# A change to a kernel

A Trainium2 kernel in raw Bass. Each change is traced through the code before it is run; then its result is given, and at the end why.

## The inputs

From the reference program:

~~~python
kernel_name = 'mk_macaron_d1_jaxref_r8_b66e17'
~~~

The reference program's inputs, by name, type and shape:

~~~text
L0_attn_x: float32 [4, 512, 128]
L0_attn_ln1_g: float32 [128]
L0_attn_ln1_b: float32 [128]
L0_attn_wq: float32 [128, 128]
L0_attn_wk: float32 [128, 128]
L0_attn_wv: float32 [128, 128]
L0_attn_wo: float32 [128, 128]
L0_attn_ln2_g: float32 [128]
L0_attn_ln2_b: float32 [128]
L0_attn_w1: float32 [128, 512]
L0_attn_w2: float32 [512, 128]
L0_ffn_router_W: float32 [128, 8]
L0_ffn_router_b: float32 [8]
L0_ffn_W1: float32 [8, 128, 512]
L0_ffn_b1: float32 [8, 512]
L0_ffn_W2: float32 [8, 512, 128]
L0_ffn_b2: float32 [8, 128]
~~~

## The kernel

This version passes the check below. Parts that the changes do not touch are left out, as marked.

~~~python
import numpy as np
import concourse.bass as bass
from concourse import mybir
from contextlib import ExitStack
P = 128
D = 128
B = 4
S = 512
TOK = B * S
T = TOK // P
GT = S // P
NG = T // GT
NE = 8
# ... lines 14 to 19 left out
NT = (TOK + NE * (P - 1)) // P
NV = NG * NE
TPE = TOK // P
TPE_BITS = TPE.bit_length() - 1
UPTO = [(S * (g + 1) + NE * (P - 1)) // P for g in range(NG)]
BACK = {17: (0, 1), 18: (2, 3), 20: (4, 5), 21: (6, 7)}
PARTS = 2
NV1 = PARTS * NE
SURE = (TOK - S - NE * (P - 1) + P - 1) // P
CODES = NE * TPE + 1
MEAN_AT, RSTD_AT, TOK_AT, LG_AT = D, D + 1, D + 2, D + 4
PW = LG_AT + NE
FILL = CODES * P * PW // P
UNROLL = 8
RING = 4
FIRST = 3
# ... lines 36 to 42 stand in the diff
EPS = 1e-5
MAGIC = 1.5 * 2.0 ** 23
W1_AT, B1_AT, B2_AT, W2_AT, EW = 0, F, F + FC, F + FC + D, F + FC + D + FC * D
CW = W2_AT
def bc(ap, shape):
    return ap.broadcast_to(list(shape))
def macaron_kernel(nc, x_d, g1_d, b1_d, wq_d, wk_d, wv_d, wo_d, g2_d, b2_d, w1_d, w2_d,
                   rw_d, rb_d, ew1_d, eb1_d, ew2_d, eb2_d, out_d):
    f32, bf16, f16 = mybir.dt.float32, mybir.dt.bfloat16, mybir.dt.float16
# ... lines 52 to 58 left out
    row_scr = nc.dram_tensor("row_scratch", [CODES * P, PW], f32, kind="Internal").ap()
# ... lines 60 to 63 left out
    with ctx:
        def sb(name, shape, dt=f32):
            return ctx.enter_context(nc.sbuf_tensor(name, shape, dt))
        def sem(name):
            return ctx.enter_context(nc.semaphore(name))
# ... lines 69 to 93 left out
        ident = sb("ident", [P, P])
        ones_bf = sb("ones_bf", [P, P], bf16)
        before = sb("before", [P, P], bf16)
        bmask = sb("bmask", [P, H, DH])
        hmask = sb("hmask", [P, H])
        prefer = sb("prefer", [P, NE])
        rowid = sb("rowid", [P, P], f16)
        tileid = sb("tileid", [P, NT])
        token1 = sb("token1", [P, T])
        mhalf = sb("mhalf", [P, GT, 2])
        sel_end = sb("sel_end", [NV, NG, NE])
# ... lines 105 to 111 stand in the diff
        lg = sb("lg", [P, T, NE])
        lmax = sb("lmax", [P, T])
        ex = sb("ex", [P, T, NE])
        key = sb("key", [P, T, NE])
        kmax = sb("kmax", [P, T])
        oh = sb("oh", [P, T, NE], bf16)
        psum_e = sb("psum_e", [P, T])
        gate = sb("gate", [P, T])
        eid = sb("eid", [P, NT], i32)
        codei = sb("codei", [P, NT], i32)
        v3 = sb("v3", [P, T, NE])
        pos = sb("pos", [P, T])
        qf = sb("qf", [P, T])
        rf = sb("rf", [P, T])
        inq = sb("inq", [P, T, NT], f16)
# ... lines 127 to 135 stand in the diff
        inr = sb("inr", [P, T, P], f16)
        off_row = sb("off_row", [P, ROWS_BY_ACT, P], f16)
        minus_token1 = sb("minus_token1", [P, T])
        srcu = sb("srcu", [P, NT], u32)
        Xg = sb("Xg", [P, UNROLL, D])
        ewc_own = sb("ewc_own", [P, UNROLL, CW])
        xT = sb("xT", [D, RING, P])
        hT = sb("hT", [P, RING, F])
        ysb = sb("ysb", [P, NT, D])
        Yg = xnT
        pay = sb("pay", [P, T, PW])
# ... lines 147 to 153 stand in the diff
        sum1 = sb("sum1", [P, NT])
        gate1 = sb("gate1", [P, NT])
        h1 = sb("h1", [P, 2, GT, D])
        h1T = sb("h1T", [D, 2, S])
        eqrq = sb("eqrq", [D, 2, 2, S])
        eq, rq = eqrq[:, 0, :, :], eqrq[:, 1, :, :]
        Xp = eqrq[:, :, :, :].rearrange("p a b s -> p (a b s)")[:, 0:UNROLL * PW].rearrange("p (u w) -> p u w", w=PW)
        phiq = sb("phiq", [D, 2, S])
# ... lines 162 to 173 left out
        bank = [ctx.enter_context(nc.psum_tensor(f"bank{i}", [P, 512], f32)) for i in range(8)]
# ... lines 175 to 177 left out
        whole_ready = sem("whole_ready")
# ... lines 179 to 181 left out
        const_ready = sem("const_ready")
        pool_chain = sem("pool_chain")
        dve_chain = sem("dve_chain")
# ... lines 185 to 199 left out
        oh_ready = sem("oh_ready")
        rank_ps = sem("rank_ps")
        eid_ready = sem("eid_ready")
        inq_ready = sem("inq_ready")
        sums_ready = sem("sums_ready")
        hits_ps = sem("hits_ps")
        hits_ready = sem("hits_ready")
        counts_ps = sem("counts_ps")
        tcol_ready = sem("tcol_ready")
# ... lines 209 to 215 stand in the diff
        off_ready = sem("off_ready")
        inr_by_act = sem("inr_by_act")
        inr_by_pool = sem("inr_by_pool")
        experts_loaded = sem("experts_loaded")
        src_ps = sem("src_ps")
        src_ready = sem("src_ready")
        g_in = [sem(f"g_in{u}") for u in range(UNROLL)]
        ewc_in = [sem(f"ewc_in{u}") for u in range(UNROLL)]
# ... lines 224 to 273 left out
        pay_ready = sem("pay_ready")
# ... lines 275 to 278 left out
        codes_ready = sem("codes_ready")
# ... lines 280 to 286 left out
        def picks(m, g=NG - 1):
            return m * len(PICKS[0]) + 1 + [first + n > g for first, n in PICKS[m]].index(True)
# ... lines 289 to 303 left out
        def expert_of(code):
            return within(within(code - (code >> (TPE_BITS + 3)), NE * TPE - 1) >> TPE_BITS, NE - 1)
        def load_rows(eng, t, code):
            eng.dma_start(Xp[:, t.ahead, :], row_scr_v[bass.ds(code, 1), :, :].squeeze(0)).then_inc(xp_in[t.ahead], 16)
# ... lines 308 to 327 left out
        def _(sp):
            for g in range(NG):
                sp.dma_start(x[:, g * GT:(g + 1) * GT, :], x_v[:, g, :, :]).then_inc(x_in[g], 16)
            sp.dma_start(rb[:, :], rb_d.unsqueeze(0).broadcast_to([P, NE])).then_inc(rb_in, 16)
            sp.dma_start(eb1r[:, :], eb1_d.rearrange("e (c p) -> (e c) p", p=P)).then_inc(eb_in, 16)
            sp.dma_start(ew[:, :, B2_AT:W2_AT], eb2_d.unsqueeze(0).broadcast_to([P, NE, D])).then_inc(ew_in, 16)
# ... lines 334 to 343 left out
            sp.wait_ge(whole_ready, 1)
            codes = load_list(sp, codei[0:1, 0:NT], NE * TPE - 1)
# ... lines 346 to 365 left out
            sp.wait_ge(codes_ready, 1)
            codes = load_list(sp, lists[0:1, 0:NT], CODES - 1)
            sp.wait_ge(b2_halved, 1)
            sp.wait_ge(experts_loaded, 1)
# ... lines 370 to 386 left out
        def _(pool):
            chain = [0]
            def link(ins):
                chain[0] += 1
                ins.then_inc(pool_chain, 1)
                pool.wait_ge(pool_chain, chain[0])
            g = nc.gpsimd
            g.memset(ident[:, :], 0.0).then_inc(pool_chain, 1)
            g.memset(ones_bf[:, :], 1.0).then_inc(pool_chain, 1)
            g.memset(bmask[:, :, :], 1.0).then_inc(pool_chain, 1)
            g.memset(hmask[:, :], 1.0).then_inc(pool_chain, 1)
            g.memset(before[:, :], 1.0).then_inc(pool_chain, 1)
            g.memset(avg[:, :], 1.0 / D).then_inc(pool_chain, 1)
            g.memset(sel_end[:, :, :], 1.0).then_inc(pool_chain, 1)
            g.memset(sel_gap[:, :, :], 1.0).then_inc(pool_chain, 1)
            g.memset(sel_step[:, :, :], 0.0).then_inc(pool_chain, 1)
            g.memset(add_step[:, 0:1], 0.0).then_inc(pool_chain, 1)
# ... lines 404 to 410 stand in the diff
                            pattern=[[-1, P]], channel_multiplier=1).then_inc(const_ready, 1)
            g.iota(prefer[:, :], [[-1, NE]], base=NE, channel_multiplier=0,
                   allow_small_or_imprecise_dtypes=True).then_inc(const_ready, 1)
            g.affine_select(out=before[:, :], in_=before[:, :], compare_op=ALU.is_gt, fill=0.0, base=0,
                            pattern=[[1, P]], channel_multiplier=-1).then_inc(const_ready, 1)
            def where(t, op, base, pattern, p, fill):
                return g.affine_select(out=t, in_=t, compare_op=op, fill=fill, base=base, pattern=pattern,
                                       channel_multiplier=p)
            last_e = add_step[:, 1:2]
            def end_selectors():
                g.iota(ecapb[:, :, :], [[0, GT], [TOK, NE]], base=0, channel_multiplier=0,
                       allow_small_or_imprecise_dtypes=True).then_inc(const_ready, 1)
                link(where(sel_end[:, :, :], ALU.is_ge, -NE * (NG - 1), [[NE, NG], [0, NE]], 1, 0.0))
                link(where(sel_end[:, :, :], ALU.is_ge, NE * (NG + 1) - 1, [[-NE, NG], [0, NE]], -1, 0.0))
                link(where(sel_gap[:, :, :], ALU.is_ge, -NE * (NG - 1) - 1, [[NE, NG], [-1, NE]], 1, 0.0))
                link(where(sel_gap[:, :, :], ALU.is_ge, NE * NG, [[-NE, NG], [1, NE]], -1, 0.0))
                g.tensor_tensor(out=sel_end[:, :, :], in0=sel_end[:, :, :], in1=sel_gap[:, :, :], op=ALU.subtract
                                ).then_inc(const_ready, 1)
            def step_selectors():
                link(where(sel_step[:, :, :], ALU.not_equal, -NE * (NG - 1), [[NE, NG], [-1, NE]], 1, -1.0))
                link(where(sel_step[:, :, 0:NE - 1], ALU.not_equal, -NE * NG - 1, [[NE, NG], [-1, NE - 1]], 1, 1.0))
                where(sel_step[:, :, NE - 1:NE], ALU.not_equal, -NE * (NG - 1), [[NE, NG], [0, 1]], 1, 1.0
                      ).then_inc(const_ready, 1)
            def first_rstd(n):
                ts = slice(n * GT, (n + 1) * GT)
                pool.wait_ge(stats_ready, n + 1)
                link(g.tensor_scalar(vin[:, n % 2, :, 0:1], mv[:, ts, 1:2], 1.0, EPS, ALU.mult, ALU.add))
                g.tensor_tensor(out=rstd[:, ts, 0:1], in0=vin[:, n % 2, :, 0:1], in1=mhalf[:, :, 0:1], op=ALU.pow
                                ).then_inc(rstd_ready, 1)
            def normaliser(at):
# ... lines 441 to 444 left out
                g.tensor_scalar(vin[:, a, :, 0:1], v, 1.0, EPS, ALU.mult, ALU.add).then_inc(pool_chain, 1)
                chain[0] += 1
                if kind == "m1":
                    pool.wait_ge(pool_chain, chain[0])
                    g.tensor_tensor(out=v, in0=vin[:, a, :, 0:1], in1=mhalf[:, :, 0:1], op=ALU.pow).then_inc(rstd_ready, 1)
                    return
                if kind == "l":
                    g.tensor_scalar(nmean[:, a, :, :], mv[:, ts, 0:1], -1.0, None, ALU.mult).then_inc(pool_chain, 1)
                    chain[0] += 1
                    pool.wait_ge(pool_chain, chain[0])
                    link(g.tensor_tensor(out=rstd[:, ts, 0:1], in0=vin[:, a, :, 0:1], in1=mhalf[:, :, 0:1], op=ALU.pow))
                    g.tensor_tensor(out=shift[:, ts, 0:1], in0=rstd[:, ts, 0:1], in1=nmean[:, a, :, :],
                                    op=ALU.mult).then_inc(rstd_ready, 1)
                    return
                pool.wait_ge(pool_chain, chain[0])
# ... lines 460 to 462 left out
            pool.wait_ge(const_ready, 2)
# ... lines 464 to 466 left out
            for i in range(NG):
                at = where(last_e, ALU.not_equal, -(NE * (i + 1) - 1), [[0, 1]], 1, -float(TPE * (NE - 1)))
                if i + 1 < NG:
                    link(at)
            at.then_inc(const_ready, 1)
            g.iota(rowid[:, :], [[1, P]], base=0, channel_multiplier=0,
                   allow_small_or_imprecise_dtypes=True).then_inc(const_ready, 1)
            g.iota(tileid[:, :], [[1, NT]], base=0, channel_multiplier=0,
                   allow_small_or_imprecise_dtypes=True).then_inc(const_ready, 1)
            g.iota(token1[:, :].rearrange("p (b j) -> p b j", j=GT), [[S, NG], [1, GT]], base=1, channel_multiplier=GT,
                   allow_small_or_imprecise_dtypes=True).then_inc(const_ready, 1)
            g.iota(minus_token1[:, :].rearrange("p (b j) -> p b j", j=GT), [[-S, NG], [-1, GT]], base=-1,
                   channel_multiplier=-GT, allow_small_or_imprecise_dtypes=True).then_inc(const_ready, 1)
            for t in range(POOL_ROWS * GT, (POOL_ROWS + 1) * GT):
                last = g.tensor_scalar(xn[:, t, :], x[:, t, :], mv[:, t, 0:1], rstd[:, t, 0:1], ALU.subtract, ALU.mult)
            last.then_inc(xn_by_pool, 1)
            pool.wait_ge(rf_ready, 1)
            for t in range(T - ROWS_BY_ACT - ROWS_BY_POOL, T - ROWS_BY_ACT):
                g.tensor_scalar(inr[:, t, :], rowid[:, :], rf[:, t:t + 1], token1[:, t:t + 1], ALU.is_equal, ALU.mult
                                ).then_inc(inr_by_pool, 1)
            for m_, pat in ((bmask[:, :, :], [[-DH, H], [0, DH]]), (hmask[:, :], [[-DH, H]])):
                link(g.affine_select(out=m_, in_=m_, compare_op=ALU.is_ge, fill=0.0, base=0,
# ... lines 489 to 495 stand in the diff
            g.memset(vx[:, :, :, D:D + 1], 1.0).then_inc(ones_ready, 1)
            def move_rows():
                def gather(k):
                    if k >= UNROLL:
                        pool.wait_ge(xg_T, k - UNROLL + 1)
                    g.indirect_dma_start(out=Xg[:, k % UNROLL, :], out_offset=None, in_=xn_scr,
                                         in_offset=bass.IndirectOffsetOnAxis(ap=srcu[:, k:k + 1], axis=0)
                                         ).then_inc(g_in[k % UNROLL], 16)
# ... lines 504 to 518 left out
            def first_rows(b):
                pool.wait_ge(a_ready, b + 1)
                pool.wait_ge(h1T_ps, b - 1)
                for t in range(b * GT, (b + 1) * GT):
                    last = g.tensor_scalar(h1[:, b % 2, t % GT, :], x[:, t, :], rstd[:, t, 1:2], shift[:, t, 1:2],
                                           ALU.mult, ALU.add)
                last.then_inc(h1_by_pool, 1)
            def second_rows(b):
# ... lines 527 to 531 left out
                for t in range(b * GT, (b + 1) * GT):
                    last = g.tensor_scalar(h1[:, b % 2, t % GT, :], xi[:, t, :], rstd[:, t, 0:1], shift[:, t, 0:1],
                                           ALU.mult, ALU.add)
                last.then_inc(h2_by_pool, 1)
            def residuals(b):
# ... lines 537 to 540 left out
                g.tensor_tensor(out=xi[:, b * GT:(b + 1) * GT, :], in0=xi[:, b * GT:(b + 1) * GT, :],
                                in1=x[:, b * GT:(b + 1) * GT, :], op=ALU.add).then_inc(res_ready, 1)
# ... lines 543 to 560 left out
            g.tensor_scalar(gb[:, 2:4], gb[:, 2:4], 10.0, None, ALU.mult).then_inc(gb_ready, 1)
            g.tensor_scalar(ew[:, :, B1_AT:W2_AT], ew[:, :, B1_AT:W2_AT], 0.5, None, ALU.mult).then_inc(b2_halved, 1)
# ... lines 563 to 584 left out
        def _(act):
# ... lines 586 to 594 left out
            def exponentials():
                act.wait_ge(lg_ready, picks(0))
# ... lines 597 to 633 left out
            def row_hits():
                act.wait_ge(const_ready, 12)
# ... lines 636 to 739 left out
            lookup(2, range(2, FC))
            lookup(3, range(2))
            take_xn(1, 1)
            lookup(3, range(2, FC))
            take_xn(1, 2)
            take_last_xn()
            nc.scalar.preload_act_table(ACT.Exp)
            act.wait_ge(codes_ready, 1)
# ... lines 748 to 753 stand in the diff
        @block.tensor
        def _(pe):
            mm = nc.tensor.matmul
            def keep_warm(n):
                for _ in range(n):
                    mm(bank[2][:, :], ones_bf[:, :], bc(ones_bf[:, :].unsqueeze(1), [P, 4, P]), start=True, stop=True)
            pe.wait_ge(const_ready, 2)
            keep_warm(5)
            def turn_xn(m, g):
# ... lines 763 to 769 left out
                for j in range(GT):
                    t = g * GT + j
                    last = nc.tensor.transpose(bank[xn_bank(m, g)][:, j * P:(j + 1) * P],
                                               pay[:, t, 0:D] if m else x[:, t, :], ident[:, :])
                last.then_inc(xnT_ps, 1)
            def turn_last(j):
# ... lines 776 to 778 left out
                turned = nc.tensor.transpose(bank[0 if j < 2 else 4][:, j * P:(j + 1) * P],
                                             pay[:, T - GT + j, 0:D], ident[:, :])
                if j % 2 == 1:
                    turned.then_inc(xnT_ps, 1)
            def logits_last(n):
# ... lines 784 to 786 left out
                for j in range(2 * n, 2 * n + 2):
                    last = mm(bank[5][:, j * NE:(j + 1) * NE], xnT[:, T - GT + j, :], rwc[:, :], start=True, stop=True)
                if n == 1:
                    last.then_inc(logits_ps, 1)
            def logits(m, g):
                pe.wait_ge(xnT_ready, m * NG + g + 1)
                pe.wait_ge(rwc_ready, 1)
                if m == 1 and g >= 1:
                    pe.wait_ge(pos_ready, g)
                at = 0 if m else g % 2 * GT
                for j in range(GT):
                    last = mm(bank[logits_bank(m, g)][:, (at + j) * NE:(at + j + 1) * NE], xnT[:, g * GT + j, :], rwc[:, :], start=True, stop=True)
# ... lines 799 to 808 stand in the diff
                   start=True, stop=False, skip_group_check=True)
# ... lines 810 to 839 stand in the diff
                    pe.wait_ge(ohsum_ready, b)
                    mm(R, ones_bf[:, :], bc(ohsum[:, :].unsqueeze(1), [P, GT, NE]), start=False, stop=False,
                       skip_group_check=True)
                for j in range(GT - 1):
                    last = mm(R[:, (j + 1) * NE:GT * NE], ones_bf[:, :],
                              bc(oh[:, b * GT + j, :].unsqueeze(1), [P, GT - 1 - j, NE]),
                              start=False, stop=j == GT - 2, skip_group_check=True)
                last.then_inc(rank1_ps, 1)
# ... lines 848 to 864 stand in the diff
                    if t < T - ROWS_BY_ACT - ROWS_BY_POOL:
                        pe.wait_ge(inr_ready, t + 1)
                    elif t < T - ROWS_BY_ACT:
                        pe.wait_ge(inr_by_pool, t + 1 - (T - ROWS_BY_ACT - ROWS_BY_POOL))
                    else:
                        pe.wait_ge(inr_by_act, t + 1 - (T - ROWS_BY_ACT))
                    last = mm(bank[4][:, 0:NT], inr[:, t, :], inq[:, t, :], start=t == 0, stop=t == T - 1)
                last.then_inc(src_ps, 1)
            def experts(m, e):
                def turn(k):
# ... lines 875 to 879 left out
                    nc.tensor.transpose(bank[t.parity][:, 0:P], Xg[:, t.ahead, :], ident[:, :]).then_inc(xg_T, 1)
                def up(k):
# ... lines 882 to 884 left out
                    for c in range(FC):
                        last = mm(up_bank(k, c)[:, c * P:(c + 1) * P], ewc[t.ahead][:, c * P:(c + 1) * P],
# ... lines 887 to 891 left out
                def down(k):
# ... lines 893 to 898 left out
                    for c in range(FC):
                        last = mm(bank[4 + t.parity][:, 0:D], hT[:, t.slot, c * P:(c + 1) * P],
# ... lines 901 to 903 left out
                keep_warm(2 if m else 1)
# ... lines 905 to 914 left out
            mm(bank[4][:, 0:NE], avg[:, :], rw[:, :], start=True, stop=True).then_inc(rwmean_ps, 1)
            turn_xn(0, 1)
            for g in range(NG):
                if g + 2 < NG:
                    turn_xn(0, g + 2)
                if g < 2:
                    keep_warm(1)
                logits(0, g)
                if g == 1:
                    pe.wait_ge(eb_in, 16)
                    nc.tensor.transpose(bank[7][:, 0:NE * FC], eb1r[:, :], ident[0:NE * FC, 0:NE * FC]).then_inc(eb1_T, 1)
            keep_warm(4)
            ranks()
            tile_list()
            keep_warm(2)
# ... lines 930 to 932 left out
            keep_warm(10)
            experts(0, e)
            pe.wait_ge(w_in, 16 * 10)
            keep_warm(2)
            def turn1(b):
# ... lines 938 to 941 left out
                for j in range(GT):
                    last = nc.tensor.transpose(bank[0][:, j * P:(j + 1) * P], h1[:, b % 2, j, :], ident[:, :])
                last.then_inc(h1T_ps, 1)
            def keys_values(b):
# ... lines 946 to 950 left out
                for bk, at, done in ((3, 0, k_ps), (4, D, v_ps)):
                    for j in range(GT):
                        last = mm(bank[bk][:, j * D:(j + 1) * D], h1T[:, b % 2, j * P:(j + 1) * P],
                                  wkv[:, at:at + D], start=True, stop=True)
                    last.then_inc(done, 1)
            def queries(b):
                if b >= 1:
                    pe.wait_ge(q_out, b)
                mm(bank[2][:, :], wq[:, :], h1T[:, b % 2, :], start=True, stop=True).then_inc(q_ps, 1)
            def sum_kv(b):
# ... lines 961 to 963 left out
                for j in range(GT):
                    last = mm(bank[5][:, 0:D + 1], phik[:, s, j, :], vx[:, s, j, :], start=j == 0, stop=j == GT - 1)
                last.then_inc(kvsum_ps, 1)
            def numerators(b):
# ... lines 968 to 972 left out
                for j in range(GT):
                    last = mm(bank[6 + j // 2][:, (j % 2) * (D + H):(j % 2 + 1) * (D + H)],
                              phiq[:, s, j * P:(j + 1) * P], KVm[:, s, :], start=True, stop=True)
                last.then_inc(num_ps, 1)
            def turn_att(b):
                pe.wait_ge(att_ready, b + 1)
                for j in range(GT):
                    last = nc.tensor.transpose(bank[1][:, j * P:(j + 1) * P], att[:, b % 2, j, :], ident[:, :])
                last.then_inc(attT_ps, 1)
            def project(b):
                pe.wait_ge(attT_ready, b + 1)
                for j in range(GT):
                    last = mm(bank[6][:, j * P:(j + 1) * P], attT[:, b % 2, j * P:(j + 1) * P], wo[:, :],
                              start=True, stop=True)
                last.then_inc(wo_ps, 1)
            def turn2(b):
# ... lines 989 to 994 left out
                for j in range(GT):
                    last = nc.tensor.transpose(bank[0][:, j * P:(j + 1) * P], h1[:, b % 2, j, :], ident[:, :])
                last.then_inc(h2T_ps, 1)
            def up2(b, chunks=range(FC)):
                pe.wait_ge(h2T_ready, b + 1)
                for c in chunks:
# ... lines 1001 to 1003 left out
                    mm(hidden_bank(c)[:, :], w1[:, c * P:(c + 1) * P], h1T[:, b % 2, :], start=True, stop=True
                       ).then_inc(u_ps, 1)
            def down2(b):
# ... lines 1007 to 1009 left out
                for j in range(GT):
# ... lines 1011 to 1017 left out
                    for c in range(FC):
                        last = mm(row_bank(b, j)[:, j * P:(j + 1) * P], actT[:, b % 2, c, j * P:(j + 1) * P],
# ... lines 1020 to 1046 left out
            turn2(3)
            for b in range(1, B):
                if b + 1 < B:
                    up2(b + 1)
                turn_xn(1, b - 1)
                down2(b)
            turn_last(2)
            logits_last(0)
            keep_warm(1)
# ... lines 1056 to 1062 stand in the diff
            pe.wait_ge(list_ready, 1)
            e = load_list(pe, lists[0:1, NT:2 * NT], NE - 1)
            mm(bank[2][:, 0:P], ones_bf[:, :], ones_bf[:, :], start=True, stop=True).then_inc(experts_loaded, 1)
            keep_warm(8)
            experts(1, e)
        @block.vector
        def _(dve):
            chain = [0]
            v = nc.vector
            def link(ins):
                chain[0] += 1
                ins.then_inc(dve_chain, 1)
                dve.wait_ge(dve_chain, chain[0])
            def later(ins):
                chain[0] += 1
                ins.then_inc(dve_chain, 1)
                return chain[0]
# ... lines 1080 to 1087 left out
            def pick(m, g, n=1):
# ... lines 1089 to 1093 left out
                link(v.tensor_tensor(out=lg_at,
                                     in0=bank[logits_bank(m, g)][:, 0:nt * NE].rearrange("p (t e) -> p t e", e=NE),
                                     in1=bc(scale, [P, nt, NE]), op=ALU.mult))
                link(v.tensor_tensor(out=lg_at, in0=lg_at,
                                     in1=bc(rb[:, :].unsqueeze(1), [P, nt, NE]), op=ALU.add))
                link(v.tensor_reduce(lmax[:, ts], lg_at, AX, ALU.max))
                v.tensor_tensor(out=lg_at, in0=lg_at, in1=bc(lmax[:, ts].unsqueeze(2), [P, nt, NE]),
                                op=ALU.subtract).then_inc(lg_ready, 1)
                dve.wait_ge(lg_ready, picks(m, g))
                if m == 0 and g == 0:
                    dve.wait_ge(const_ready, 3)
                link(v.scalar_tensor_tensor(out=key[:, ts, :], in0=lg_at, scalar=0.0,
                                            in1=bc(prefer[:, :].unsqueeze(1), [P, nt, NE]),
                                            op0=ALU.is_ge, op1=ALU.mult))
                link(v.tensor_reduce(kmax[:, ts], key[:, ts, :], AX, ALU.max))
                v.tensor_tensor(out=oh[:, ts, :], in0=key[:, ts, :], in1=bc(kmax[:, ts].unsqueeze(2), [P, nt, NE]),
                                op=ALU.is_equal).then_inc(oh_ready, 1)
            def gates():
                dve.wait_ge(ex_ready, 1)
                link(v.tensor_reduce(psum_e[:, :], ex[:, :, :], AX, ALU.add))
                link(v.reciprocal(gate[:, :], psum_e[:, :]))
                link(v.tensor_scalar(gate[:, :], gate[:, :], 0.5, None, ALU.mult))
            def row_hits(tiles):
                for t in tiles:
                    v.tensor_scalar(inr[:, t, :], rowid[:, :], rf[:, t:t + 1], token1[:, t:t + 1],
                                    ALU.is_equal, ALU.mult).then_inc(inr_ready, 1)
            def first_shift(g):
                ts = slice(g * GT, (g + 1) * GT)
                dve.wait_ge(rstd_ready, g + 1)
                v.scalar_tensor_tensor(out=shift[:, ts, 0:1], in0=rstd[:, ts, 0:1], scalar=-1.0, in1=mv[:, ts, 0:1],
                                       op0=ALU.mult, op1=ALU.mult).then_inc(shift_ready, 1)
            def list_sources():
                dve.wait_ge(src_ps, 1)
                v.tensor_scalar(srcu[:, :], bank[4][:, 0:NT], 1.0, 0.0, ALU.subtract, ALU.max).then_inc(src_ready, 1)
            def route():
# ... lines 1129 to 1139 stand in the diff
                                     in1=oh[:, :, :], op=ALU.mult))
# ... lines 1141 to 1165 stand in the diff
                                     op=ALU.mult))
                link(v.tensor_reduce(ktok[:, :], kq[:, :, :], AX, ALU.add))
                v.scalar_tensor_tensor(out=posu[:, :], in0=ktok[:, :], scalar=float(P), in1=rf[:, :],
                                       op0=ALU.mult, op1=ALU.add).then_inc(posu_ready, 1)
                gates()
            def place(b):
                ts = slice(b * GT, (b + 1) * GT)
                R = bank[5][:, GT * NE:2 * GT * NE].rearrange("p (t e) -> p t e", e=NE)
                dve.wait_ge(rank1_ps, b + 1)
                link(v.tensor_tensor(out=v3[:, ts, :], in0=R, in1=oh[:, ts, :], op=ALU.mult))
                with nc.allow_low_precision(reason="a sum of one whole number below 2 to the 14 and zeros"):
                    v.tensor_reduce(posu1[:, ts], v3[:, ts, :], AX, ALU.add).then_inc(pos_ready, 1)
                if b + 1 < NG:
                    with nc.allow_low_precision(reason="sums of up to 16 ones"):
                        v.tensor_reduce(ohsum[:, :], oh[:, 0:(b + 1) * GT, :].rearrange("p t e -> p e t"), AX, ALU.add
# ... lines 1181 to 1201 stand in the diff
                    dve.wait_ge(xg_T, m * NT + 1 + t.k)
                    v.tensor_copy(xT[:, t.slot, :], bank[t.parity][:, 0:P]).then_inc(xT_ready, 1)
                def take_y(k):
                    t = Tile(k)
                    dve.wait_ge(y_ps, m * NT + 1 + t.k)
                    if m == 0:
                        v.tensor_tensor(out=ysb[:, t.k, :], in0=bank[4 + t.parity][:, 0:D],
                                        in1=ewc[t.ahead][:, B2_AT:W2_AT], op=ALU.add).then_inc(y_ready, 1)
                    else:
                        dve.wait_ge(dve_chain, rest_done[k])
                        v.scalar_tensor_tensor(out=ysb[:, k, :], in0=bank[4 + t.parity][:, 0:D],
                                               scalar=gate1[:, k:k + 1], in1=ysb[:, k, :], op0=ALU.mult, op1=ALU.add
                                               ).then_inc(o_ready, 1)
                def normal(k):
# ... lines 1216 to 1219 left out
                    v.tensor_scalar(Xg[:, t.ahead, :], Xp[:, t.ahead, 0:D], Xp[:, t.ahead, MEAN_AT:MEAN_AT + 1],
                                    Xp[:, t.ahead, RSTD_AT:RSTD_AT + 1], ALU.subtract, ALU.mult).then_inc(xg_ready, 1)
                rest_done = {}
                def rest_of_rows(k):
                    t = Tile(k)
                    dve.wait_ge(ex1_ready, k + 1)
                    link(v.tensor_reduce(sum1[:, k:k + 1], ex1[:, t.ahead, :], AX, ALU.add))
                    link(v.reciprocal(gate1[:, k:k + 1], sum1[:, k:k + 1]))
                    rest_done[k] = later(v.scalar_tensor_tensor(
                        out=ysb[:, k, :], in0=ewc[t.ahead][:, B2_AT:W2_AT], scalar=gate1[:, k:k + 1],
                        in1=Xp[:, t.ahead, 0:D], op0=ALU.mult, op1=ALU.add))
# ... lines 1231 to 1250 left out
            def take_back(tiles):
# ... lines 1252 to 1254 left out
                for t in tiles:
                    x_done = v.scalar_tensor_tensor(out=x[:, t, :], in0=Yg[:, t, :], scalar=gate[:, t:t + 1],
                                                    in1=x[:, t, :], op0=ALU.mult, op1=ALU.add)
# ... lines 1258 to 1263 left out
            def first_variances(b):
# ... lines 1265 to 1268 left out
                v.tensor_scalar(avar[:, ts, 0:1], mv[:, ts, 1:2], 1.0, EPS, ALU.mult, ALU.add).then_inc(a_var, 1)
                v.tensor_scalar(avar[:, ts, 1:2], mv[:, ts, 1:2], 1.0 + EPS, EPS * EPS, ALU.mult, ALU.add).then_inc(a_var, 1)
# ... lines 1271 to 1275 left out
            def finish_rstd(b):
                ts = slice(b * GT, (b + 1) * GT)
                dve.wait_ge(a_guess, b + 1)
                link(v.scalar_tensor_tensor(out=astep[:, :, :], in0=aguess[:, ts, :], scalar=-0.5, in1=aguess[:, ts, :],
                                            op0=ALU.mult, op1=ALU.mult))
                link(v.tensor_tensor(out=astep[:, :, :], in0=astep[:, :, :], in1=avar[:, ts, :], op=ALU.mult))
                link(v.scalar_tensor_tensor(out=rstd[:, ts, :], in0=astep[:, :, :], scalar=1.5, in1=aguess[:, ts, :],
                                            op0=ALU.add, op1=ALU.mult))
                v.scalar_tensor_tensor(out=shift[:, ts, :], in0=rstd[:, ts, :], scalar=-1.0,
                                       in1=bc(mv[:, ts, 0:1], [P, GT, 2]), op0=ALU.mult, op1=ALU.mult).then_inc(a_ready, 1)
            def combine(g):
                dve.wait_ge(yb_in[g], 16 * GT)
                for t in range(g * GT, (g + 1) * GT):
                    last = v.scalar_tensor_tensor(out=x[:, t, :], in0=Yg[:, t, :], scalar=gate[:, t:t + 1],
                                                  in1=x[:, t, :], op0=ALU.mult, op1=ALU.add)
                link(last)
            def begin0(g):
                dve.wait_ge(x_in[g], 16)
                statistics("m0", g, x)
            dve.wait_ge(const_ready, 2)
# ... lines 1296 to 1302 stand in the diff
            v.tensor_tensor(out=rwc[:, :], in0=rw[:, :], in1=bank[4][:, 0:NE], op=ALU.subtract).then_inc(rwc_ready, 1)
            first_shift(0)
            begin0(2)
            first_shift(1)
            begin0(3)
            dve.wait_ge(rb_in, 16)
            pick(0, 0, 2)
            first_shift(2)
# ... lines 1311 to 1317 left out
            def phi(dst, e, r, done):
                v.scalar_tensor_tensor(out=dst, in0=e, scalar=1.0, in1=r, op0=ALU.min, op1=ALU.add).then_inc(done, 1)
# ... lines 1320 to 1327 left out
            def mask_kv(b):
                s = b % 2
                if b == 0:
                    dve.wait_ge(const_ready, 14)
                dve.wait_ge(kvsum_ps, b + 1)
                v.tensor_tensor(out=KVm[:, s, 0:D], in0=bank[5][:, 0:D], in1=bmask[:, :, :].rearrange("p h e -> p (h e)"),
                                op=ALU.mult)
                v.tensor_scalar(KVm[:, s, D:D + H], hmask[:, :], bank[5][:, D:D + 1], None, ALU.mult
                                ).then_inc(KVm_ready, 1)
            def divide(b):
# ... lines 1338 to 1340 left out
                for j in range(2):
                    last = v.tensor_scalar(den[:, s, 2 * j:2 * j + 2, :], nd[j][:, :, D:D + H], 1e-6, None, ALU.add)
                link(last)
                link(v.reciprocal(rden[:, s, :, :], den[:, s, :, :]))
                for j in range(2):
                    ts = slice(2 * j, 2 * j + 2)
                    last = v.tensor_tensor(
                        out=att[:, s, ts, :].rearrange("p t (h e) -> p t h e", e=DH),
                        in0=nd[j][:, :, 0:D].rearrange("p t (h e) -> p t h e", e=DH),
                        in1=bc(rden[:, s, ts, :].unsqueeze(3), [P, 2, H, DH]), op=ALU.mult)
                last.then_inc(att_ready, 1)
            def residual(b):
# ... lines 1353 to 1355 left out
                v.tensor_tensor(out=xb, in0=bank[6][:, :].rearrange("p (t d) -> p t d", d=D), in1=xb, op=ALU.add
# ... lines 1357 to 1401 left out
            for b in range(B - 1):
# ... lines 1403 to 1408 left out
                v.tensor_tensor(out=pay[:, b * GT:(b + 1) * GT, 0:D],
                                in0=bank[6 + b % 2][:, :].rearrange("p (t d) -> p t d", d=D),
                                in1=xi[:, b * GT:(b + 1) * GT, :], op=ALU.add).then_inc(x3_ready, 1)
                dve.wait_ge(x3_ready, b + 1)
                statistics("m1", b, pay[:, :, 0:D], pay[:, :, MEAN_AT:RSTD_AT + 1])
            def last_rows(j):
                t = T - GT + j
                dve.wait_ge(w2_ps, B + j)
                v.tensor_tensor(out=pay[:, t, 0:D], in0=row_bank(B - 1, j)[:, j * P:(j + 1) * P], in1=xi[:, t, :], op=ALU.add
                                ).then_inc(x3_ready, 1)
                dve.wait_ge(x3_ready, B + j)
                return later(v.bn_stats(stat[:, j, :], pay[:, t, 0:D]))
# ... lines 1421 to 1426 left out
            dve.wait_ge(dve_chain, last_rows(3))
# ... lines 1428 to 1458 left out
~~~

## The check

Each version is built for the chip and then run in the instruction-level simulator with its race detector on. The run must end, and the outputs must be finite and agree with the reference within bounds. A version can fail by a data race, a semaphore race, a deadlock, NaN or inf, wrong values, a read of memory that it has not written, or a refusal by the build. The simulator fills memory that was never written with NaN and refuses most reads of bytes that still belong to an earlier tile.

## Change 1, to the kernel above

~~~diff
--- before.py
+++ after.py
@@ -36,7 +36,7 @@
 LEAD = 4
 AHEAD = UNROLL + 2
 ROWS_BY_ACT = 4
-ROWS_BY_POOL = 2
+ROWS_BY_POOL = 3
 POOL_ROWS = 2
 W2_BY_ACT = 3
 WARM_START, WARM_FRONT, WARM_ROUTE, WARM_GATHER, WARM_STEP, WARM_TAIL = 14, 6, 16, 14, 6, 10
@@ -105,7 +105,8 @@
         sel_gap = sb("sel_gap", [NV, NG, NE])
         sel_step = sb("sel_step", [NV, NG, NE])
         add_step = sb("add_step", [NV, 2])
-        whole = sb("whole", [NV1, 1])
+        whole = sb("whole", [1, NV])
+        whole1 = sb("whole1", [1, NV1])
         ecapb = sb("ecapb", [P, GT, NE], bf16)
         ones_v = sb("ones_v", [NV, P])
         xnT = sb("xnT", [D, T, P])
@@ -127,9 +128,7 @@
         hits = sb("hits", [P, 1])
         sums = sb("sums", [P, NG, NE])
         tcol = sb("tcol", [NV, 1])
-        steps = sb("steps", [NV, 2])
         inv = sb("inv", [NV, NT])
-        code = sb("code", [P, NT])
         kq = sb("kq", [P, T, NT])
         ktok = sb("ktok", [P, T])
         posu = sb("posu", [P, T], u32)
@@ -147,7 +146,6 @@
         ohsum = sb("ohsum", [P, NE], bf16)
         posu1 = sb("posu1", [P, T], u32)
         tcol1 = sb("tcol1", [NV1, 1])
-        steps1 = sb("steps1", [NV1, 2])
         inv1 = sb("inv1", [NV1, NT])
         lists = sb("lists", [P, 2 * NT], i32)
         ex1 = sb("ex1", [P, UNROLL, NE])
@@ -209,7 +207,6 @@
         steps_ps = sem("steps_ps")
         inv_ready = sem("inv_ready")
         code_ps = sem("code_ps")
-        code_ready = sem("code_ready")
         posu_ready = sem("posu_ready")
         inr_ready = sem("inr_ready")
         rf_ready = sem("rf_ready")
@@ -404,7 +401,9 @@
             g.memset(add_step[:, 1:2], float(TPE)).then_inc(pool_chain, 1)
             g.memset(ones_v[:, :], 1.0).then_inc(pool_chain, 1)
             g.memset(whole[:, :], (P - 1.0) / P - 0.498046875).then_inc(pool_chain, 1)
-            chain[0] += 13
+            g.memset(whole1[:, 0:NE], -0.498046875).then_inc(pool_chain, 1)
+            g.memset(whole1[:, NE:NV1], (P - 1.0) / P - 0.498046875).then_inc(pool_chain, 1)
+            chain[0] += 15
             g.memset(mhalf[:, :, :], -0.5).then_inc(const_ready, 1)
             pool.wait_ge(pool_chain, chain[0])
             g.affine_select(out=ident[:, :], in_=ident[:, :], compare_op=ALU.not_equal, fill=1.0, base=0,
@@ -489,7 +488,6 @@
                                      pattern=pat, channel_multiplier=1))
                 g.affine_select(out=m_, in_=m_, compare_op=ALU.is_ge, fill=0.0, base=DH - 1,
                                 pattern=[[-s_, n_] for s_, n_ in pat], channel_multiplier=-1).then_inc(const_ready, 1)
-            where(whole[:, :], ALU.is_ge, NE - 1, [[0, 1]], -1, -0.498046875).then_inc(pay_ready, 1)
             g.memset(pay[:, :, TOK_AT + 1:LG_AT], 0.0).then_inc(pay_ready, 1)
             g.iota(pay[:, :, TOK_AT:TOK_AT + 1].bitcast(i32).squeeze(2).rearrange("p (b j) -> p b j", j=GT),
                    [[S, NG], [1, GT]], base=0, channel_multiplier=GT).then_inc(pay_ready, 1)
@@ -748,6 +746,7 @@
             codes = load_list(act, lists[0:1, 0:SURE], CODES - 1)
             for g in range(NG - 1):
                 act.wait_ge(scattered[g], 16 * GT)
+            act.wait_ge(experts_loaded, 1)
             for k in range(SURE):
                 load_rows(act, Tile(k), codes[k])
             experts(1)
@@ -799,10 +798,14 @@
                 last.then_inc(logits_ps, 1)
             def ranks():
                 R = bank[3]
+                pe.wait_ge(oh_ready, picks(0, 0))
+                pe.wait_ge(const_ready, 10)
+                mm(bank[5][0:NV, 0:1], whole[:, :], ones_v[0:1, 0:1], start=True, stop=False, skip_group_check=True)
+                mm(bank[5][0:NV, 2:4], ident[0:NV, 0:NV], add_step[:, :], start=False, stop=False, skip_group_check=True)
                 pe.wait_ge(oh_ready, picks(0))
-                pe.wait_ge(const_ready, 5)
-                mm(bank[5][:, 4:5], oh[:, :, :].rearrange("p t e -> p (t e)"), ones_bf[:, 0:1], start=True, stop=True
+                mm(bank[4][:, 4:5], oh[:, :, :].rearrange("p t e -> p (t e)"), ones_bf[:, 0:1], start=True, stop=True
                    ).then_inc(hits_ps, 1)
+                mm(bank[6][:, 0:NT], ones_v[0:1, :], tileid[0:1, :], start=True, stop=False, skip_group_check=True)
                 def spread(t):
                     return bc(oh[:, t, :].unsqueeze(1), [P, T - 1 - t, NE])
                 mm(R[:, 0:T * NE], ones_bf[0:1, :], bc(ecapb[0:1, 0, :].unsqueeze(1), [1, T, NE]),
@@ -810,30 +813,38 @@
                 mm(R[:, NE:T * NE], ones_bf[:, :], spread(0), start=False, stop=False, skip_group_check=True)
                 mm(R[:, 0:NE], before[:, :], oh[:, 0, :], start=False, stop=False, skip_group_check=True)
                 mm(R[:, NE:T * NE], before[:, :], oh[:, 1:T, :], start=False, stop=False, skip_group_check=True)
+                pe.wait_ge(sums_ready, 1)
                 pe.wait_ge(hits_ready, 1)
-                pe.wait_ge(sums_ready, 1)
-                mm(bank[5][0:NV, 0:1], sums[:, :, :].rearrange("p g e -> p (g e)"), hits[:, :], start=True, stop=True
-                   ).then_inc(counts_ps, 1)
+                mm(bank[5][0:NV, 0:1], sums[:, :, :].rearrange("p g e -> p (g e)"), hits[:, :], start=False, stop=True,
+                   skip_group_check=True).then_inc(counts_ps, 1)
                 for t in range(1, T - 1):
                     last = mm(R[:, (t + 1) * NE:T * NE], ones_bf[:, :], spread(t),
                               start=False, stop=t == T - 2, skip_group_check=True)
                 last.then_inc(rank_ps, 1)
             def tile_list():
                 pe.wait_ge(tcol_ready, 1)
-                mm(bank[5][0:NV, 2:3], sel_end[:, :, :].rearrange("v g e -> v (g e)"), tcol[:, :], start=True, stop=True)
-                mm(bank[5][0:NV, 3:4], sel_step[:, :, :].rearrange("v g e -> v (g e)"), tcol[:, :], start=True, stop=True).then_inc(steps_ps, 1)
+                mm(bank[5][0:NV, 2:3], sel_end[:, :, :].rearrange("v g e -> v (g e)"), tcol[:, :],
+                   start=False, stop=True, skip_group_check=True)
+                mm(bank[5][0:NV, 3:4], sel_step[:, :, :].rearrange("v g e -> v (g e)"), tcol[:, :],
+                   start=False, stop=True, skip_group_check=True).then_inc(steps_ps, 1)
                 keep_warm(1)
                 pe.wait_ge(inv_ready, 1)
-                mm(bank[6][:, 0:NT], ones_v[0:NV - 1, :], inv[0:NV - 1, :], start=True, stop=True).then_inc(code_ps, 1)
+                mm(bank[6][:, 0:NT], ones_v[0:NV - 1, :], inv[0:NV - 1, :], start=False, stop=True,
+                   skip_group_check=True).then_inc(code_ps, 1)
             def ranks1(b):
                 ts = slice(b * GT, (b + 1) * GT)
                 R = bank[5][:, GT * NE:2 * GT * NE]
+                if b == NG - 1:
+                    mm(bank[4][0:NV1, 0:1], whole1[:, :], ones_v[0:1, 0:1], start=True, stop=False, skip_group_check=True)
+                    mm(bank[4][0:NV1, 2:4], ident[0:NV1, 0:NV1], add_step[0:NV1, :], start=False, stop=False,
+                       skip_group_check=True)
+                    mm(bank[6][:, 0:NT], ones_v[0:1, :], tileid[0:1, :], start=True, stop=False, skip_group_check=True)
                 pe.wait_ge(oh_ready, picks(1, b))
                 if b == 0:
-                    pe.wait_ge(pay_ready, 3)
+                    pe.wait_ge(pay_ready, 2)
                 if b == NG - 1:
-                    mm(bank[4][:, 4:5], oh[:, :, :].rearrange("p t e -> p (t e)"), ones_bf[:, 0:1], start=True, stop=True
-                       ).then_inc(hits_ps, 1)
+                    mm(bank[6][:, NT:NT + 1], oh[:, :, :].rearrange("p t e -> p (t e)"), ones_bf[:, 0:1],
+                       start=False, stop=True, skip_group_check=True).then_inc(hits_ps, 1)
                 mm(R, ones_bf[0:1, :], ecapb[0:1, :, :], start=True, stop=False, skip_group_check=True)
                 mm(R, before[:, :], oh[:, ts, :], start=False, stop=False, skip_group_check=True)
                 if b >= 1:
@@ -848,17 +859,18 @@
             def tile_list1():
                 first = NG - PARTS
                 pe.wait_ge(hits_ready, 2)
-                mm(bank[4][0:NV1, 0:1], sums[:, 0:PARTS, :].rearrange("p g e -> p (g e)"), hits[:, :], start=True, stop=True
-                   ).then_inc(counts_ps, 1)
+                mm(bank[4][0:NV1, 0:1], sums[:, 0:PARTS, :].rearrange("p g e -> p (g e)"), hits[:, :],
+                   start=False, stop=True, skip_group_check=True).then_inc(counts_ps, 1)
                 keep_warm(2)
                 pe.wait_ge(tcol_ready, 2)
                 mm(bank[4][0:NV1, 2:3], sel_end[0:NV1, first:NG, :].rearrange("v g e -> v (g e)"), tcol1[:, :],
-                   start=True, stop=True)
+                   start=False, stop=True, skip_group_check=True)
                 mm(bank[4][0:NV1, 3:4], sel_step[0:NV1, first:NG, :].rearrange("v g e -> v (g e)"), tcol1[:, :],
-                   start=True, stop=True).then_inc(steps_ps, 1)
+                   start=False, stop=True, skip_group_check=True).then_inc(steps_ps, 1)
                 keep_warm(2)
                 pe.wait_ge(inv_ready, 2)
-                mm(bank[6][:, 0:NT], ones_v[0:NV1 - 1, :], inv1[0:NV1 - 1, :], start=True, stop=True).then_inc(code_ps, 1)
+                mm(bank[6][:, 0:NT], ones_v[0:NV1 - 1, :], inv1[0:NV1 - 1, :], start=False, stop=True,
+                   skip_group_check=True).then_inc(code_ps, 1)
             def sources():
                 pe.wait_ge(inq_ready, 1)
                 for t in range(T):
@@ -1056,7 +1068,7 @@
             turn_last(3)
             keep_warm(4)
             logits_last(1)
-            keep_warm(5)
+            keep_warm(8)
             ranks1(NG - 1)
             tile_list1()
             keep_warm(4)
@@ -1129,11 +1141,9 @@
                 dve.wait_ge(oh_ready, picks(0))
                 dve.wait_ge(const_ready, 11)
                 dve.wait_ge(hits_ps, 1)
-                v.tensor_copy(hits[:, :], bank[5][:, 4:5]).then_inc(hits_ready, 1)
+                v.tensor_copy(hits[:, :], bank[4][:, 4:5]).then_inc(hits_ready, 1)
                 dve.wait_ge(counts_ps, 1)
-                link(v.tensor_scalar(tcol[:, :], bank[5][0:NV, 0:1], 1.0 / P, (P - 1.0) / P - 0.498046875,
-                                     ALU.mult, ALU.add))
-                v.tensor_scalar(tcol[:, :], tcol[:, :], MAGIC, MAGIC, ALU.add, ALU.subtract).then_inc(tcol_ready, 1)
+                v.tensor_scalar(tcol[:, :], bank[5][0:NV, 0:1], MAGIC, MAGIC, ALU.add, ALU.subtract).then_inc(tcol_ready, 1)
                 dve.wait_ge(rank_ps, 1)
                 R = bank[3]
                 link(v.tensor_tensor(out=v3[:, :, :], in0=R[:, 0:T * NE].rearrange("p (t e) -> p t e", e=NE),
@@ -1141,25 +1151,20 @@
                 link(v.tensor_reduce(pos[:, :], v3[:, :, :], AX, ALU.add))
                 link(v.tensor_scalar(qf[:, :], pos[:, :], 1.0 / P, -0.498046875, ALU.mult, ALU.add))
                 dve.wait_ge(steps_ps, 1)
-                steps_done = later(v.tensor_tensor(out=steps[:, :], in0=bank[5][0:NV, 2:4], in1=add_step[:, :], op=ALU.add))
+                v.tensor_scalar(inv[:, :], tileid[0:NV, :], bank[5][0:NV, 2:3], bank[5][0:NV, 3:4], ALU.is_ge, ALU.mult
+                                ).then_inc(inv_ready, 1)
                 qf_done = later(v.tensor_scalar(qf[:, :], qf[:, :], MAGIC, MAGIC, ALU.add, ALU.subtract))
-                dve.wait_ge(dve_chain, steps_done)
-                v.tensor_scalar(inv[:, :], tileid[0:NV, :], steps[:, 0:1], steps[:, 1:2], ALU.is_ge, ALU.mult
-                                ).then_inc(inv_ready, 1)
                 dve.wait_ge(dve_chain, qf_done)
                 v.scalar_tensor_tensor(out=rf[:, :], in0=qf[:, :], scalar=-float(P), in1=pos[:, :],
                                        op0=ALU.mult, op1=ALU.add).then_inc(rf_ready, 1)
                 dve.wait_ge(rf_ready, 1)
                 row_hits(range(2))
                 dve.wait_ge(code_ps, 1)
-                v.tensor_tensor(out=code[:, :], in0=bank[6][:, 0:NT], in1=tileid[:, :], op=ALU.add
-                                ).then_inc(code_ready, 1)
-                dve.wait_ge(code_ready, 1)
-                v.tensor_scalar(codei[:, :], code[:, :], NE * TPE - 1.0, None, ALU.min).then_inc(whole_ready, 1)
-                v.tensor_tensor(out=inq[:, :, :], in0=bc(code[:, :].unsqueeze(1), [P, T, NT]),
-                                in1=bc(qf[:, :].unsqueeze(2), [P, T, NT]), op=ALU.is_equal).then_inc(inq_ready, 1)
+                v.tensor_scalar(codei[:, :], bank[6][:, 0:NT], NE * TPE - 1.0, None, ALU.min).then_inc(whole_ready, 1)
                 dve.wait_ge(whole_ready, 1)
                 v.tensor_scalar(eid[:, :], codei[:, :], TPE_BITS, None, ALU.arith_shift_right).then_inc(eid_ready, 1)
+                v.tensor_tensor(out=inq[:, :, :], in0=bc(bank[6][:, 0:NT].unsqueeze(1), [P, T, NT]),
+                                in1=bc(qf[:, :].unsqueeze(2), [P, T, NT]), op=ALU.is_equal).then_inc(inq_ready, 1)
                 row_hits(range(2, T - ROWS_BY_ACT - ROWS_BY_POOL))
                 list_sources()
                 link(v.tensor_tensor(out=kq[:, :, :], in0=inq[:, :, :], in1=bc(tileid[:, :].unsqueeze(1), [P, T, NT]),
@@ -1181,21 +1186,17 @@
                                         ).then_inc(ohsum_ready, 1)
             def take_hits():
                 dve.wait_ge(hits_ps, 2)
-                v.tensor_copy(hits[:, :], bank[4][:, 4:5]).then_inc(hits_ready, 1)
+                v.tensor_copy(hits[:, :], bank[6][:, NT:NT + 1]).then_inc(hits_ready, 1)
             def list_tiles():
                 dve.wait_ge(counts_ps, 2)
-                link(v.scalar_tensor_tensor(out=tcol1[:, :], in0=bank[4][0:NV1, 0:1], scalar=1.0 / P, in1=whole[:, :],
-                                            op0=ALU.mult, op1=ALU.add))
-                v.tensor_scalar(tcol1[:, :], tcol1[:, :], MAGIC, MAGIC, ALU.add, ALU.subtract).then_inc(tcol_ready, 1)
+                v.tensor_scalar(tcol1[:, :], bank[4][0:NV1, 0:1], MAGIC, MAGIC, ALU.add, ALU.subtract).then_inc(tcol_ready, 1)
                 dve.wait_ge(steps_ps, 2)
-                link(v.tensor_tensor(out=steps1[:, :], in0=bank[4][0:NV1, 2:4], in1=add_step[0:NV1, :], op=ALU.add))
-                v.tensor_scalar(inv1[:, :], tileid[0:NV1, :], steps1[:, 0:1], steps1[:, 1:2], ALU.is_ge, ALU.mult
+                v.tensor_scalar(inv1[:, :], tileid[0:NV1, :], bank[4][0:NV1, 2:3], bank[4][0:NV1, 3:4], ALU.is_ge, ALU.mult
                                 ).then_inc(inv_ready, 1)
                 dve.wait_ge(code_ps, 2)
-                link(v.tensor_tensor(out=code[:, :], in0=bank[6][:, 0:NT], in1=tileid[:, :], op=ALU.add))
-                link(v.tensor_scalar(codei[:, :], code[:, :], NE * TPE - 1.0, None, ALU.min))
+                link(v.tensor_scalar(codei[:, :], bank[6][:, 0:NT], NE * TPE - 1.0, None, ALU.min))
                 v.tensor_scalar(lists[:, NT:2 * NT], codei[:, :], TPE_BITS, None, ALU.arith_shift_right).then_inc(list_ready, 1)
-                v.tensor_scalar(lists[:, 0:NT], code[:, :], CODES - 1.0, None, ALU.min).then_inc(codes_ready, 1)
+                v.tensor_scalar(lists[:, 0:NT], bank[6][:, 0:NT], CODES - 1.0, None, ALU.min).then_inc(codes_ready, 1)
             def experts(m):
                 def take_x(k):
                     t = Tile(k)
@@ -1296,7 +1297,8 @@
             for i in range(NG):
                 last = v.tensor_reduce(sums[:, i, :], ident[:, 0:(NG - i) * GT * NE].rearrange("p (t e) -> p e t", e=NE),
                                        AX, ALU.add)
-            last.then_inc(sums_ready, 1)
+            link(last)
+            v.tensor_scalar(sums[:, :, :], sums[:, :, :], 1.0 / P, None, ALU.mult).then_inc(sums_ready, 1)
             begin0(0)
             begin0(1)
             dve.wait_ge(rwmean_ps, 1)
~~~

### Trace

1. The hunks, in order.
 - `ROWS_BY_POOL` goes 2 to 3, which moves one `inr` row tile from DVE to Pool.
 - `whole` becomes [1, NV], and a new `whole1` [1, NV1] appears.
 - `steps`, `code`, `steps1` and `code_ready` are removed.
 - Pool gets two memsets on `whole1`, and its chain count goes 13 to 15.
 - The affine select on `whole`, which incremented `pay_ready`, goes.
 - ACT gains `act.wait_ge(experts_loaded, 1)`.
 - `ranks`, `tile_list`, `ranks1` and `tile_list1` seed banks 4, 5 and 6 by matmul and then accumulate. The `hits` columns move to bank 4 column 4 and to bank 6 column NT.
 - `keep_warm` goes 5 to 8.
 - DVE `route`, `take_hits` and `list_tiles` read PSUM directly.
 - `sums` is scaled by 1/P.

2. Row split. T = 16. The Pool range is `range(T - ROWS_BY_ACT - ROWS_BY_POOL, T - ROWS_BY_ACT)`, which is 9, 10, 11. DVE makes 0 to 8 and ACT 12 to 15. In `sources`, t = 8 waits `inr_ready` 9, t = 9 waits `inr_by_pool` 1, and t = 11 waits 3. Each count equals its producer's increments, so this closes.

3. Pool chain. Two memsets with `then_inc(pool_chain, 1)` were added and 15 = 13 + 2. `pool.wait_ge(pool_chain, chain[0])` precedes the `ident` select, which is the second `const_ready` increment. Any PE wait on `const_ready` of 2 or more therefore covers `whole` and `whole1`.

4. Is `const_ready` 10 enough for `add_step` and `tileid`? The printed increments are `mhalf` 1, `ident` 2, `prefer` 3, `before` 4, `ecapb` 5, `sel_end` 6, `sel_step` 7, `add_step` 8, `rowid` 9, `tileid` 10, `token1` 11, `minus_token1` 12 and the masks 14. These agree with ACT's wait for 12 and DVE's wait for 14. The calls to the selector functions are in left-out lines, but 10 increments include the `tileid` one in this order. Closed.

5. `pay_ready`. The increments left are the memset and the iota on `pay`, two in all, and the printed PE wait drops to 2. No other printed wait uses it.

6. Accumulation bits on bank 5. `mm(bank[5][0:NV, 0:1], whole...start=True)` clears the bits of the bank in quadrant 0 (NV = 32). The `add_step` matmul into columns 2:4 with start=False finds clear bits and overwrites. Later matmuls into columns 0, 2 and 3 find set bits and add. The Trainium skill's page on PSUM states this flag behaviour, per quadrant and column. No other start=True reaches bank 5 in that interval, since `hits` has moved to bank 4. `oh_ready` at picks(0, 0) guards the earlier logits. The definition of `logits_bank` is left out, so which logits sit in bank 5 cannot be read.

7. Bank 6 in `ranks`. `ones_v[0:1, :]` against `tileid[0:1, :]` writes tile numbers on 128 partitions with start=True, and `inv` is added later. NT = (2048 + 1016) // 128 = 23. In `ranks1` the hits go to column 23 with start=False. Its bit was cleared by the seed just issued, so it overwrites. DVE copies it before `hits_ready` 2, which PE awaits before going on, so no collision arises there.

8. Is bank 6 overwritten while DVE still reads it? In `route` the `inq` comparison reads bank 6 after `eid_ready`, but `sources` waits `inq_ready` and experts work follows it. In `list_tiles` the last read feeds `codes_ready`. Second-pass matmuls in `experts` need rows loaded after `codes_ready`. Closed.

9. The ACT wait. `experts_loaded` is incremented by PE after `list_ready`. DVE issues `list_ready` before `codes_ready`, and PE's path to it needs nothing from ACT's row loads. There is no cycle.

10. Scaling. `sums` becomes 1/128 or 0, so counts/128 are exact in fp32. With the seed `(P-1)/P - 0.498046875` the MAGIC rounding gives the ceiling. The removed scalar in `route` had the same constant for all 32 entries, and `whole` is filled with it on all NV columns. The first pass is equivalent.

11. The second pass: are the seeds of `whole1` in the removed order? The removed line was `where(whole[:, :], ALU.is_ge, NE - 1, [[0, 1]], -1, -0.498046875)`. The test is 7 - p >= 0. Where it holds the old value stays, as the `ident` select shows (not_equal keeps 0 and fills 1 on the diagonal). So partitions 0 to 7 kept `(P-1)/P - 0.498046875`, a ceiling, and 8 to 15 got -0.498046875, a floor.

12. The new lines write `whole1[:, 0:NE], -0.498046875` and `whole1[:, NE:NV1], (P - 1.0) / P - 0.498046875`. The matmul with a one-row stationary operand puts `whole1[0, v]` on partition v. So 0 to 7 now get the floor and 8 to 15 the ceiling, which is the reverse.

13. Does something reverse the parts as well? `sums[:, i, :]` sums `ident[:, 0:(NG - i) * GT * NE]`. For i = 0 that is all 16 tiles, and for i = 1 the first 12. The only edit to `sums` is the scale, and `sums[:, 0:PARTS, :]` is still flattened as (g e). Partition v < 8 is still expert v's full count. The selectors are untouched. So nothing reverses them.

14. Numbers. An expert with 250 tokens, 190 of them in the first three groups, needs 2 tiles in full and has 1 that is surely whole. Old: ceil(250/128) = 2 and floor(190/128) = 1. New: 1 and 2. From `sel_end` minus `sel_gap`, the column for g = 3 gives end(e) = the sum of part 0 up to e plus part 1 above e. If every expert had such counts, end(0) would be 1 + 7 * 2 = 15, below the 16 where the first segment ends.
 The step there is TPE - full[0] + part1[1] = 16 - 1 + 2 = 17. Tile 15, with code 7 * 16 + 1 = 113, becomes 130 and is clipped to CODES - 1 = 128, a filler tile. Expert 7's second tile is then never visited at that place. In general only the floor of each full count is allotted, so partial tiles drop out.

15. Consequence. Clipping with `CODES - 1.0`, and `NE * TPE - 1.0` before the shift for expert ids, bounds the upper side of the codes, so waits and loop counts still complete. Tokens in dropped tiles get no second-expert result. The output store is left out, so what those rows then hold is not printed.

16. A further consequence: ACT loads the first SURE = 647 // 128 = 5 tiles after `scattered[g]` for g in 0 to 2 only. With ceilings for the three-group part, such a tile can contain rows that group 3 scatters. That is a possible overlap on `row_scr`, visible only to a detector that resolves run-time row indices; values lost there are wrong as well.

17. Weighing. The bank seeding, semaphore counts and moved reads close on the printed lines. The swapped constants in `whole1` are certain on every schedule and spoil the second tile list for any ordinary counts. The most direct result is output rows that disagree with the reference. A reported race on `row_scr` or unwritten output rows showing as NaN are the lesser possibilities. The forecast is failure by wrong values.

Verdict before the run: it gives wrong values (chance of passing: 4 in 100).

### Result

The version failed with a data race.

~~~text
RaceCondition: Single-core race (core 0)
READ(row_scratch) without proper synchronization with prior op WRITE(row_scratch) that updates scattered3 to 16, but this READ only waited on scattered3 >= 0. Both are SDMA packets (numbered per (queue, engine) ring, over the whole run, in the order their producers registered them): prior is packet #51 on SWDGE queue 0 (qPoolDynamic) engine 3; current is packets on HWDGE queue of Activation (qActDynamicHW) engines 0,1,2,3,4,5,6,7,8,9,10,11,12,13,14,15 (#9 on engine 0): different DMA queues, and nothing but a waited semaphore orders packets across queues. Remedy: wait the earlier DMA's semaphor [cut]
Prior Instruction I-1368 :  PL DMACopy out=[dt.float32@row_scratch_set:[[140, 16512], [1, 140]]] in=[dt.float32@pay_set+1680:[[2240, 128], [1, 140]], dt.uint32@posu1_set+12:[[16, 128], [1, 1]], R[Pool_last_index_1366]] queue=qPoolDynamic mode=Copy oob_is_err=True cce_op=AluOpType.bypass single_packet=False ant_dge_precooked=False  update:S[scattered3]+=16
Current Instruction I-1820 : ACT DMACopy out=[dt.float32@eqrq_set+140:[[2048, 128], [1, 140]], R64[Activation_bcreg0_lo:Activation_bcreg0_hi]] in=[dt.float32@row_scratch_set:R[Activation_tmp_1818][[140, 128], [1, 140]], R64[Activation_bcreg0_lo:Activation_bcreg0_hi]] queue=qActDynamicHW mode=Copy oob_is_err=True cce_op=AluOpType.bypass single_packet=False ant_dge_precooked=True  update:S[xp_in1]+=16
~~~

## Trying a fix

Steps 11, 12 and 16 found it: the swapped `whole1` constants put a non-whole tile into the first SURE = 5, so ACT's I-1820 (`xp_in1`, tile 1) reads `row_scratch` unordered with I-1368, which raises `scattered3` to 16. The repair exchanges the constants.

~~~diff
--- before.py
+++ after.py
@@ -402,6 +402,6 @@
             g.memset(ones_v[:, :], 1.0).then_inc(pool_chain, 1)
             g.memset(whole[:, :], (P - 1.0) / P - 0.498046875).then_inc(pool_chain, 1)
-            g.memset(whole1[:, 0:NE], -0.498046875).then_inc(pool_chain, 1)
-            g.memset(whole1[:, NE:NV1], (P - 1.0) / P - 0.498046875).then_inc(pool_chain, 1)
+            g.memset(whole1[:, 0:NE], (P - 1.0) / P - 0.498046875).then_inc(pool_chain, 1)
+            g.memset(whole1[:, NE:NV1], -0.498046875).then_inc(pool_chain, 1)
             chain[0] += 15
             g.memset(mhalf[:, :, :], -0.5).then_inc(const_ready, 1)
~~~

Part 0 is rounded up over all 16 token tiles and part 1 down over the first 12, so the early list holds only tiles filled before group 3 and the three `scattered` waits cover ACT's reads. Counts and space stay as they were. What remains is a second fault hidden behind the stop, such as a bank 4 or bank 6 overlap in the second expert pass or an output bound; the printed lines show none, so a pass is expected. Chance of passing: 92 in 100.

The patched version passed the check.

The pass confirms that exchanging the two `whole1` constants cures the fault: no race is reported and the outputs agree, with ACT's waits unchanged. Nothing of the change is given up and no order is added. The bank seeding, the `ROWS_BY_POOL` split and the `experts_loaded` wait were run only together, so none is proven alone. The scatter code stands in left-out lines; the message's `pay_set+1680`, 12 * 140 elements, shows that `scattered3` counts token tile 12, the first of group 3. The patched version was not run on a chip.

## Why change 1 failed

The second list opens with part 1, and `SURE` counts the tiles there that the code guarantees whole. ACT waits `scattered[g]` only for `range(NG - 1)`. The same waits stand in the kernel before the change and are enough there, since rounding part 1 down kept group 3's rows out of those tiles.

A chip could be harmed in the same way: the Trainium skill's DMA page says only a completion semaphore orders such DMAs. Stale rows could be loaded (not run).

The trace in hindsight. Steps 11 to 13 reached the cause and step 16 named the race, but step 17 ranked it below wrong values. Step 16 set it aside as "visible only to a detector that resolves run-time row indices", without following k = 1. The message prints that address only as a register, but the load of k = 0 and the patched version lack the same wait and were not reported, so the detector did resolve the rows. With step 14's own 190 tokens, ceil(190/128) = 2 makes k = 1 expert 0's second tile, where the expert's tokens 191 to 250 belong to group 3. That load comes before any output can be compared.

Step 14 also miscounts. With its counts the ends for e = 0 to 7 are 15 - e, so seven steps of 17 have applied by tile 15: 113 + 7 * 17 = 232, not 130, though still clipped to 128. The first of these steps applies already at tile 9, with 82 in place of 65, since `inv1[0:NV1 - 1, :]` drops e = 7. Its line that "only the floor of each full count is allotted" fails on those counts too: tiles 0 to 3 have codes 0, 1, 16 and 17, two tiles each for experts 0 and 1 where the floor is one.

To carry over. When a change alters how a tile list is built, by its rounding for instance, check every early load that omits a wait because the old list kept its rows clear of a later writer. The unordered read may be reported before any wrong output is compared.
